# A change to a kernel

A Trainium2 kernel in Tile for eight cores. Each change is traced through the code before it is run; then its result is given, and at the end why.

## The inputs

From the reference program:

~~~python
kernel_name = 'mk_hybrid_d1_jaxref_r8_ac2b22'
~~~

The reference program's inputs, by name, type and shape, before any split over the cores:

~~~text
L0_attn_a_x: bfloat16 [4, 512, 128]
L0_attn_a_norm_weight: bfloat16 [128]
L0_attn_a_w_qkv: bfloat16 [384, 128]
L0_attn_a_temperature: bfloat16 [8, 1, 1]
L0_attn_a_w_out: bfloat16 [128, 128]
L0_attn_b_W_qkv: bfloat16 [128, 384]
L0_attn_b_b_qkv: bfloat16 [384]
L0_attn_b_W_proj: bfloat16 [128, 128]
L0_attn_b_b_proj: bfloat16 [128]
L0_ffn_router_w: bfloat16 [8, 128]
L0_ffn_actor_w1: bfloat16 [50, 128]
L0_ffn_actor_b1: bfloat16 [50]
L0_ffn_actor_w2: bfloat16 [6, 50]
L0_ffn_actor_b2: bfloat16 [6]
L0_ffn_gate_w: bfloat16 [8, 336, 128]
L0_ffn_up_w: bfloat16 [8, 336, 128]
L0_ffn_down_w: bfloat16 [8, 128, 336]
~~~

## The kernel

This version passes the check below.

~~~python
import math
from concourse import bass, mybir
from concourse.masks import make_identity
from concourse.replica_groups import *
from concourse.libnrt import *
dt = mybir.dt
A = mybir.AluOpType
F = mybir.ActivationFunctionType
AX = mybir.AxisListType
BF, H16, F32 = dt.bfloat16, dt.float16, dt.float32
GRP = [list(range(8))]
NEG = -1e30
SC = 8 ** -0.5
T1, T2, T3, T4 = -math.log(9.0), -math.log(3.0), math.log(0.85 / 0.15), math.log(19.0)
GS = 2.0 ** -9
def input_shard_spec():
    c8 = ("core_a", "core_b", "hbm")
    return {
        "L0_attn_a_x": (("core_a", "core_b"), None, None),
        "L0_ffn_gate_w": (c8, None, None),
        "L0_ffn_up_w": (c8, None, None),
        "L0_ffn_down_w": (c8, None, None),
    }
def popc(m):
    return bin(m).count("1")
WARM = {}
class Filled:
    def __init__(self, eng):
        self.eng, self.n, self.src = eng, 0, None
    def ahead(self):
        for _ in range(WARM.get(self.n, 0) if self.src else 0):
            ps, a = self.src
            self.eng.matmul(ps[:], lhsT=a[:], rhs=a[:], start=True, stop=True)
        self.n += 1
    def matmul(self, *a, **k):
        self.ahead()
        return self.eng.matmul(*a, **k)
    def transpose(self, *a, **k):
        self.ahead()
        return self.eng.transpose(*a, **k)
class Turn:
    def __init__(self, pool, n):
        self.pool, self.n, self.k = pool, n, 0
    def tile(self, shape, d, name):
        self.k += 1
        return self.pool.tile(shape, d, name=f"{name}{self.k % self.n}")
def kernel(tc, ins, outs):
    nc = tc.nc
    V, S, P, T = nc.vector, nc.scalar, nc.gpsimd, Filled(nc.tensor)
    xin = ins["L0_attn_a_x"]
    out = outs[0]
    ET = mybir.EngineType
    with tc.sbuf_pool(name="c", bufs=1) as c, tc.sbuf_pool(name="w", bufs=2) as w, \
            tc.psum_pool(name="pt", bufs=1) as pt, tc.psum_pool(name="pg", bufs=1) as pg, \
            tc.psum_pool(name="pu", bufs=1) as pu, \
            tc.psum_pool(name="pw", bufs=1) as pw, \
            tc.manual_schedule(engines={ET.PE, ET.Activation, ET.DVE, ET.Pool}):
        pt, pg, pu = Turn(pt, 3), Turn(pg, 2), Turn(pu, 2)
        def sb(shape, d, name):
            return c.tile(shape, d, name=name)
        x4 = sb([128, 4, 128], BF, "x4")
        gw = sb([112, 3, 128], BF, "gw")
        uw = sb([112, 3, 128], BF, "uw")
        dw = sb([128, 336], BF, "dw")
        wqkv = sb([128, 3, 128], BF, "wqkv")
        nwb = sb([128, 1], BF, "nwb")
        tpb = sb([128, 1], BF, "tpb")
        wo = sb([128, 128], BF, "wo")
        w1 = sb([50, 128], BF, "w1")
        rw = sb([8, 128], BF, "rw")
        w2 = sb([6, 50], BF, "w2")
        b1b = sb([128, 1], BF, "b1b")
        b2b = sb([1, 6], BF, "b2b")
        wb = sb([128, 3, 128], BF, "wb")
        wp = sb([128, 128], BF, "wp")
        bq3 = sb([128, 3], BF, "bq3")
        bp = sb([1, 128], BF, "bp")
        b1x = ins["L0_ffn_actor_b1"].rearrange("(p o) -> p o", o=1)
        tp = ins["L0_attn_a_temperature"].rearrange("h a b -> h (a b)")
        L = nc.sync.dma_start
        L(out=x4[:], in_=xin[0].rearrange("(p t) c -> p t c", t=4))
        nc.scalar.dma_start(out=gw[:], in_=ins["L0_ffn_gate_w"][0].rearrange("(p t) h -> p t h", t=3))
        L(out=uw[:], in_=ins["L0_ffn_up_w"][0].rearrange("(p t) h -> p t h", t=3))
        nc.scalar.dma_start(out=wqkv[:], in_=ins["L0_attn_a_w_qkv"].rearrange("(k p) c -> p k c", k=3))
        L(out=dw[:], in_=ins["L0_ffn_down_w"][0])
        L(out=nwb[:], in_=ins["L0_attn_a_norm_weight"].rearrange("(p o) -> p o", o=1))
        L(out=tpb[:], in_=tp.unsqueeze(1).to_broadcast([8, 16, 1]))
        L(out=wo[:], in_=ins["L0_attn_a_w_out"][:, :])
        L(out=w1[:], in_=ins["L0_ffn_actor_w1"][:, :])
        L(out=rw[:], in_=ins["L0_ffn_router_w"][:, :])
        P.memset(b1b[:], 8.0)
        L(out=b1b[0:50], in_=b1x)
        L(out=b1b[64:114], in_=b1x)
        L(out=w2[:], in_=ins["L0_ffn_actor_w2"][:, :])
        L(out=b2b[:], in_=ins["L0_ffn_actor_b2"].rearrange("(o p) -> o p", o=1))
        L(out=wb[:], in_=ins["L0_attn_b_W_qkv"].rearrange("d (k e) -> d k e", k=3))
        L(out=wp[:], in_=ins["L0_attn_b_W_proj"][:, :])
        L(out=bq3[:], in_=ins["L0_attn_b_b_qkv"].rearrange("(k p) -> p k", p=128))
        L(out=bp[:], in_=ins["L0_attn_b_b_proj"].rearrange("(o p) -> o p", o=1))
        hv = nc.vector.partition_id() % 2
        S.preload_act_table_set("natural_log_exp_and_others")
        idb = sb([128, 128], BF, "idb")
        make_identity(nc, idb[:])
        idh = sb([128, 128], H16, "idh")
        onesb = sb([128, 128], BF, "onesb")
        V.memset(onesb[:], 1.0)
        wps = pw.tile([128, 128], F32, name="wps")
        T.src = (wps, onesb)
        eps11 = sb([128, 1], F32, "eps11")
        V.memset(eps11[:], 1e-11)
        nT4 = sb([128, 1], F32, "nT4")
        V.memset(nT4[:], -T4)
        eps5 = sb([128, 1], F32, "eps5")
        V.memset(eps5[:], 1e-5)
        onesh = sb([128, 128], H16, "onesh")
        V.memset(onesh[:], 1.0)
        zrow = sb([1, 256], BF, "zrow")
        V.memset(zrow[:], 0.0)
        mhalf = sb([128, 2], F32, "mhalf")
        V.memset(mhalf[:], -0.5)
        w1p = sb([64, 128], BF, "w1p")
        V.memset(w1p[:], 0.0)
        w2n = sb([8, 64], F32, "w2n")
        V.memset(w2n[:], 0.0)
        b2c = sb([1, 8], F32, "b2c")
        V.memset(b2c[:], -1e4)
        pick = sb([1, 64], F32, "pick")
        V.memset(pick[:], 0.0)
        V.memset(pick[:, 50:51], 1.0 / 16)
        w2f = sb([128, 16], F32, "w2f")
        V.memset(w2f[:], 0.0)
        make_identity(nc, idh[:])
        blk = sb([8, 8, 16], BF, "blk")
        P.memset(blk[:], -NEG)
        P.affine_select(out=blk[:], in_=blk[:], compare_op=A.is_equal, fill=0.0, base=0,
                        pattern=[[-1, 8], [0, 16]], channel_multiplier=1)
        neg = sb([1, 128], BF, "neg")
        P.memset(neg[:], NEG)
        blk1 = sb([8, 128], BF, "blk1")
        P.memset(blk1[:], 1.0)
        P.affine_select(out=blk1[:], in_=blk1[:].rearrange("p (a b) -> p a b", a=8), compare_op=A.is_equal, fill=0.0, base=0,
                        pattern=[[-1, 8], [0, 16]], channel_multiplier=1)
        idf = sb([128, 128], F32, "idf")
        P.tensor_copy(out=idf[:], in_=idb[:])
        tri = sb([128, 2, 8, 8], F32, "tri")
        P.memset(tri[:], 0.0)
        for e in range(1, 8):
            P.memset(tri[:, :, e, 0:e], 1.0)
        after = sb([128, 2, 8, 8], F32, "after")
        for e in range(8):
            P.memset(after[:, :, e, :], (7.0 - e) / 8)
        myg = sb([128, 336], BF, "myg")
        myu = sb([128, 336], BF, "myu")
        myd = sb([112, 3, 128], BF, "myd")
        psg = pt.tile([128, 336], BF, name="tp")
        for t in range(3):
            T.transpose(psg[:, t * 112:(t + 1) * 112], gw[:, t, :], idb[:112, :112])
        psu = pt.tile([128, 336], BF, name="tp")
        for t in range(3):
            T.transpose(psu[:, t * 112:(t + 1) * 112], uw[:, t, :], idb[:112, :112])
        psd = pg.tile([112, 3, 128], BF, name="g")
        dw3 = dw[:].rearrange("h (p t) -> h t p", t=3)
        for t in range(3):
            T.transpose(psd[:, t, :], dw3[:, t, :], idb[:])
        psw = pu.tile([128, 3, 128], BF, name="u")
        for k in range(3):
            T.transpose(psw[:, k, :], wqkv[:, k, :], idb[:])
        mv = sb([128, 4, 2], F32, "mv")
        z = sb([128, 4, 128], H16, "z")
        rs = sb([128, 4], F32, "rs")
        st4 = sb([128, 4, 6], F32, "st4")
        for t in range(4):
            V.bn_stats(out=st4[:, t, :], in_=x4[:, t, :])
        for t in range(4):
            V.bn_aggr(out=mv[:, t, :], in_=st4[:, t, :])
        V.tensor_copy(out=myg[:], in_=psg[:])
        lnv = sb([128, 4], F32, "lnv")
        S.activation(out=lnv[:], in_=mv[:, :, 1], func=F.Ln, scale=1.0 + 1e-6, bias=eps11[:])
        S.activation(out=rs[:], in_=lnv[:], func=F.Exp, scale=-0.5)
        S.copy(out=myu[:], in_=psu[:])
        S.copy(out=myd[:], in_=psd[:])
        for t in range(4):
            V.tensor_scalar(out=z[:, t, :], in0=x4[:, t, :], scalar1=mv[:, t, 0:1], scalar2=rs[:, t:t + 1],
                            op0=A.subtract, op1=A.mult)
        nw = sb([128, 1], F32, "nw")
        P.tensor_copy(out=nw[:], in_=nwb[:])
        etmp = sb([128, 1], F32, "etmp")
        P.tensor_scalar(out=etmp[:], in0=tpb[:], scalar1=math.log(1.0 / GS), scalar2=None, op0=A.add)
        allg = sb([128, 8, 336], BF, "allg")
        allu = sb([128, 8, 336], BF, "allu")
        alld = sb([112, 8, 384], BF, "alld")
        with tc.collective(replica_groups=GRP, shared_outs=[allg[:], allu[:], alld[:]], sems=3) as cc:
            i1 = cc.remote_dma_broadcast_einops(allg[:], myg[:], remote_sem=cc.sems[0], repeat="R p f -> S p R f")
            P.tensor_copy(out=w1p[0:50, :], in_=w1[:])
            b1f = sb([128, 1], F32, "b1f")
            P.tensor_copy(out=b1f[:], in_=b1b[:])
            P.tensor_scalar(out=w2n[0:6, 0:50], in0=w2[:], scalar1=0.5, scalar2=None, op0=A.mult)
            P.tensor_copy(out=b2c[:, 0:6], in_=b2b[:])
            allx = [sb([128, 8, 128], BF, f"allx_{j}") for j in range(2)]
            for j in range(2):
                P.memset(allx[j][:], 0.0)
            idm = sb([128, 4, 128], BF, "idm")
            for i, cf in enumerate((2.0, 7.0, 5.0, 2.5)):
                P.tensor_scalar(out=idm[:, i, :], in0=idb[:], scalar1=cf, scalar2=None, op0=A.mult)
            bqb = sb([128, 2, 128], BF, "bqb")
            P.tensor_copy(out=bqb[:, 0, :], in_=bq3[:, 0:1].to_broadcast([128, 128]))
            P.tensor_copy(out=bqb[:, 1, :], in_=bq3[:, 2:3].to_broadcast([128, 128]))
            i2 = cc.remote_dma_broadcast_einops(allu[:], myu[:], remote_sem=cc.sems[1], repeat="R p f -> S p R f")
            i3 = cc.remote_dma_broadcast_einops(alld[:], myd[:].rearrange("p t h -> p (t h)"), remote_sem=cc.sems[2], repeat="R p f -> S p R f")
            cc.wait_inc(cc.sems[0], i1, acquire=[allg[:]])
            cc.wait_inc(cc.sems[1], i2, acquire=[allu[:]])
            cc.wait_inc(cc.sems[2], i3, acquire=[alld[:]])
        wT = sb([128, 3, 128], H16, "wT")
        wqkT = wT[:, 0:2, :].rearrange("p k o -> p (k o)")
        S.activation(out=wT[:], in_=psw[:], func=F.Copy, scale=nw[:])
        G = pg.tile([128, 128], F32, name="g")
        for t in range(4):
            T.matmul(G[:], lhsT=z[:, t, :], rhs=z[:, t, :], start=(t == 0), stop=(t == 3))
        zo = sb([128, 2, 128], H16, "zo")
        V.tensor_copy(out=zo[:].unsqueeze(2), in_=z[:].rearrange("p (j h) c -> p j h c", h=2)[:, :, bass.ds(hv, 1), :])
        Gs = sb([128, 128], H16, "Gs")
        V.tensor_scalar(out=Gs[:], in0=G[:], scalar1=GS, scalar2=None, op0=A.mult)
        xo = sb([128, 2, 128], BF, "xo")
        V.tensor_copy(out=xo[:].unsqueeze(2), in_=x4[:].rearrange("p (j h) c -> p j h c", h=2)[:, :, bass.ds(hv, 1), :])
        pso = pt.tile([128, 128], BF, name="tp")
        T.transpose(pso[:], wo[:], idb[:])
        pszo = pt.tile([128, 256], H16, name="tp")
        for j in range(2):
            T.transpose(pszo[:, j * 128:(j + 1) * 128], zo[:, j, :], idh[:])
        GW = pu.tile([128, 256], F32, name="u")
        T.matmul(GW[:], lhsT=Gs[:], rhs=wqkT, start=True, stop=True)
        zoT = sb([128, 256], H16, "zoT")
        S.copy(out=zoT[:], in_=pszo[:])
        prod = sb([128, 256], H16, "prod")
        V.tensor_tensor(out=prod[:], in0=GW[:], in1=wqkT, op=A.mult)
        gwk = sb([128, 128], H16, "gwk")
        S.copy(out=gwk[:], in_=GW[:, 128:256])
        NR = pg.tile([128, 130], F32, name="g")
        T.matmul(NR[:, 0:128], lhsT=onesh[:], rhs=prod[:, 128:256], start=True, stop=True)
        T.matmul(NR[:, 128:129], lhsT=prod[:, 0:128], rhs=onesh[:, 0:1], start=True, stop=True)
        SS = pu.tile([128, 128], F32, name="u")
        T.matmul(SS[:], lhsT=neg[:], rhs=onesb[0:1, :], start=True, stop=False)
        T.matmul(SS[:], lhsT=blk1[:], rhs=blk[:].rearrange("p a b -> p (a b)"), start=False, stop=False)
        T.matmul(SS[:], lhsT=wT[:, 0, :], rhs=gwk[:], start=False, stop=True)
        nrm = sb([128, 130], F32, "nrm")
        V.tensor_scalar(out=nrm[:, 0:129], in0=NR[:, 0:129], scalar1=1e-24 * GS, scalar2=None, op0=A.max)
        psv = pt.tile([128, 256], F32, name="tp")
        T.matmul(psv[:], lhsT=wT[:, 2, :], rhs=zoT[:], start=True, stop=True)
        S.activation(out=nrm[:, 0:129], in_=nrm[:, 0:129], func=F.Ln, scale=1.0 / GS)
        rk = sb([128, 128], F32, "rk")
        rq = sb([128, 1], F32, "rq")
        S.activation(out=rk[:], in_=nrm[:, 0:128], func=F.Exp, scale=-0.5)
        S.activation(out=rq[:], in_=nrm[:, 128:129], func=F.Exp, scale=-0.5, bias=etmp[:])
        woT = sb([128, 128], H16, "woT")
        S.copy(out=woT[:], in_=pso[:])
        lg = sb([128, 128], F32, "lg")
        mx = sb([128, 1], F32, "mx")
        V.tensor_tensor_reduce(out=lg[:], in0=SS[:], in1=rk[:], scale=1.0, scalar=-3e38, op0=A.mult, op1=A.max, accum_out=mx[:])
        nmx = sb([128, 1], F32, "nmx")
        V.tensor_scalar(out=nmx[:], in0=mx[:], scalar1=rq[:], scalar2=-1.0, op0=A.mult, op1=A.mult)
        at = sb([128, 128], F32, "at")
        sm = sb([128, 1], F32, "sm")
        vT = sb([128, 256], H16, "vT")
        S.copy(out=vT[:], in_=psv[:])
        S.activation(out=at[:], in_=lg[:], func=F.Exp, bias=nmx[:], scale=rq[:], accum_out=sm[:])
        psr = pt.tile([128, 72], BF, name="tp")
        T.transpose(psr[:, 0:64], w1p[:], idb[:64, :64])
        T.transpose(psr[:, 64:72], rw[:], idb[:8, :8])
        rwT = sb([128, 72], BF, "rwT")
        V.tensor_copy(out=rwT[:], in_=psr[:])
        V.reciprocal(out=sm[:], in_=sm[:])
        ath = sb([128, 128], H16, "ath")
        V.tensor_scalar(out=ath[:], in0=at[:], scalar1=sm[:], scalar2=None, op0=A.mult)
        ps2 = pt.tile([128, 8], F32, name="tp")
        for o in (0, 64):
            T.matmul(ps2[o:o + 64, :], lhsT=w2n[:], rhs=idf[0:8, 0:8], start=True, stop=False)
            T.matmul(ps2[o:o + 64, :], lhsT=pick[:], rhs=b2c[:], start=False, stop=True)
        V.tensor_copy(out=w2f[0:64, 0:8], in_=ps2[0:64, :])
        V.tensor_copy(out=w2f[64:128, 8:16], in_=ps2[64:128, :])
        Bp = pg.tile([128, 128], F32, name="g")
        T.matmul(Bp[:], lhsT=ath[:], rhs=woT[:], start=True, stop=True)
        Bh = sb([128, 128], H16, "Bh")
        V.tensor_copy(out=Bh[:], in_=Bp[:])
        x1 = [sb([128, 128], F32, f"x1_{j}") for j in range(2)]
        Y = [pu.tile([128, 128], F32, name="u") for _ in range(2)]
        for j in range(2):
            T.matmul(Y[j][:], lhsT=vT[:, j * 128:(j + 1) * 128], rhs=Bh[:], start=True, stop=True)
        def ln_rstd(x, n, j, act=False):
            m = sb([128, 2], F32, f"mv{n}{j}")
            st = sb([128, 6], F32, f"bst{n}{j}")
            v = sb([128, 1], F32, f"ve{n}{j}")
            r = sb([128, 1], F32, f"r{n}{j}")
            V.bn_stats(out=st[:], in_=x[:])
            V.bn_aggr(out=m[:], in_=st[:])
            if act:
                S.activation(out=v[:], in_=m[:, 1:2], func=F.Ln, bias=eps5[:])
                S.activation(out=r[:], in_=v[:], func=F.Exp, scale=-0.5)
            else:
                V.tensor_scalar(out=v[:], in0=m[:, 1:2], scalar1=1e-5, scalar2=None, op0=A.add)
                P.tensor_tensor(out=r[:], in0=v[:], in1=mhalf[:, 0:1], op=A.pow)
            return m, r
        def norm(out, x, mr):
            V.tensor_scalar(out=out[:], in0=x[:], scalar1=mr[0][:, 0:1], scalar2=mr[1][:], op0=A.subtract, op1=A.mult)
        BL = [(e, t) for e in range(8) for t in range(3)]
        class FFN:
            def __init__(f, n):
                f.n = n
                f.zf, f.zT, f.zL, f.psz = [None] * 2, [None] * 2, [None] * 2, [None] * 2
                f.g, f.u, f.uc, f.s = [[[None] * 6, [None] * 6] for _ in range(4)]
                f.h = [[None] * 6, [None] * 6]
                f.y = [[None] * 4, [None] * 4]
                f.pr = [[None] * 3, [None] * 3]
                f.O = [None] * 2
            def znorm(f, x, mr, j):
                f.zf_norm(x, mr, j)
                f.zt(j)
            def zf_norm(f, x, mr, j):
                f.zf[j] = sb([128, 128], F32, f"zf{f.n}{j}")
                norm(f.zf[j], x, mr)
            def zt(f, j):
                f.psz[j] = pt.tile([128, 128], F32, name="tp") if f.n == 1 else pg.tile([128, 128], F32, name="g")
                T.transpose(f.psz[j][:], f.zf[j][:], idf[:])
            def zevac(f, j):
                f.zT[j] = sb([128, 128], H16, f"zT{f.n}{j}")
                V.tensor_copy(out=f.zT[j][:], in_=f.psz[j][:])
            def zlow(f, j):
                f.zL[j] = sb([128, 128], H16, f"zL{f.n}{j}")
                V.tensor_tensor(out=f.zL[j][:], in0=f.psz[j][:], in1=f.zT[j][:], op=A.subtract)
            def gate(f, j, q):
                f.g[j][q] = pg.tile([128, 4, 128], F32, name="g")
                for i, (e, t) in enumerate(BL[4 * q:4 * q + 4]):
                    T.matmul(f.g[j][q][0:112, i, :], lhsT=allg[:, e, t * 112:(t + 1) * 112], rhs=f.zT[j][:], start=True, stop=True)
            def silu(f, j, q):
                f.s[j][q] = w.tile([112, 4, 128], H16, name=f"s{j}{q}")
                S.activation(out=f.s[j][q][:], in_=f.g[j][q][0:112], func=F.Silu)
            def up(f, j, q):
                f.u[j][q] = pu.tile([128, 4, 128], F32, name="u")
                for i, (e, t) in enumerate(BL[4 * q:4 * q + 4]):
                    T.matmul(f.u[j][q][0:112, i, :], lhsT=allu[:, e, t * 112:(t + 1) * 112], rhs=f.zT[j][:], start=True, stop=True)
            def uevac(f, j, q):
                f.uc[j][q] = w.tile([112, 4, 128], H16, name=f"uc{j}{q}")
                S.copy(out=f.uc[j][q][:], in_=f.u[j][q][0:112])
            def mul(f, j, q, eng, u):
                f.h[j][q] = w.tile([112, 4, 128], H16, name=f"h{j}{q}")
                eng.tensor_tensor(out=f.h[j][q][:], in0=f.s[j][q][:], in1=u, op=A.mult)
            def router(f):
                f.R = pg.tile([128, 144], F32, name="g")
                for j in range(2):
                    for src, a, b in ((f.zT[j], True, False), (f.zL[j], False, True)):
                        T.matmul(f.R[j * 64:(j + 1) * 64, 16:144], lhsT=rwT[:, 0:64], rhs=src[:], start=a, stop=b)
                for j in range(2):
                    for src, a, b in ((f.zT[j], True, False), (f.zL[j], False, True)):
                        T.matmul(f.R[:, j * 8:(j + 1) * 8], lhsT=src[:], rhs=rwT[:, 64:72], start=a, stop=b)
            def klm(f):
                f.KL = pg.tile([128, 2, 8], F32, name="g")
                T.matmul(f.KL[:].rearrange("p j k -> p (j k)"), lhsT=f.ge[:], rhs=w2f[:], start=True, stop=True)
            def router_steps(f):
                t = lambda n, sh, d=F32: w.tile(sh, d, name=n)
                f.a1, f.a2, f.th, f.ge = [t(n, [128, 128]) for n in ("a1", "a2", "th", "ge")]
                f.lgt, f.dd, f.den, f.ex, f.kx, f.km, f.rank = [t(n, [128, 2, 8]) for n in ("lgt", "dd", "den", "ex", "kx", "km", "rank")]
                f.lm, f.es, f.kf = [t(n, [128, 2]) for n in ("lm", "es", "kf")]
                f.ki = t("ki", [128, 2, 8], dt.uint32)
                f.cmp, f.cmq = t("cmp", [128, 2, 8, 8]), t("cmq", [128, 2, 8, 8])
                f.sc = sb([128, 2, 8], F32, f"sc{f.n}")
                bc = lambda x: x[:].unsqueeze(2).to_broadcast([128, 2, 8])
                other = f.lgt[:].unsqueeze(2).to_broadcast([128, 2, 8, 8])
                mine = f.lgt[:].unsqueeze(3).to_broadcast([128, 2, 8, 8])
                two = lambda g: [g(j) for j in range(2)]
                return {
                    "Rm": f.router,
                    "r1": lambda: V.tensor_scalar(out=f.a1[:], in0=f.R[:, 16:144], scalar1=b1f[:], scalar2=None, op0=A.add),
                    "r2": lambda: V.tensor_copy(out=f.lgt[:], in_=f.R[:, 0:16].rearrange("p (a b) -> p a b", a=2)),
                    "r3": lambda: V.tensor_tensor(out=f.a2[:], in0=f.a1[:], in1=f.a1[:], op=A.mult),
                    "r4": lambda: V.tensor_tensor(out=f.cmp[:], in0=other, in1=mine, op=A.is_ge),
                    "q1": lambda: P.tensor_tensor(out=f.cmp[:], in0=f.cmp[:], in1=tri[:], op=A.mult),
                    "q2": lambda: P.tensor_tensor(out=f.cmq[:], in0=f.cmp[:], in1=f.cmp[:].rearrange("p a e g -> p a g e"), op=A.subtract),
                    "q3": lambda: P.tensor_tensor(out=f.cmq[:], in0=f.cmq[:], in1=after[:], op=A.add),
                    "r5": lambda: V.reduce_max(out=f.lm[:], in_=f.lgt[:], axis=AX.X),
                    "r6": lambda: V.scalar_tensor_tensor(out=f.a2[:], in0=f.a2[:], scalar=1.0 / 0.044715, in1=f.a1[:], op0=A.add, op1=A.mult),
                    "r7": lambda: V.tensor_tensor(out=f.dd[:], in0=f.lgt[:], in1=bc(f.lm), op=A.subtract),
                    "t1": lambda: S.activation(out=f.th[:], in_=f.a2[:], func=F.Tanh, scale=0.044715 * math.sqrt(2.0 / math.pi)),
                    "t2": lambda: S.activation(out=f.dd[:], in_=f.dd[:], func=F.Tanh, scale=0.5),
                    "r8": lambda: V.scalar_tensor_tensor(out=f.ge[:], in0=f.th[:], scalar=1.0, in1=f.a1[:], op0=A.add, op1=A.mult),
                    "r9": lambda: V.tensor_scalar(out=f.den[:], in0=f.dd[:], scalar1=-1.0, scalar2=1.0, op0=A.mult, op1=A.add),
                    "r10": lambda: V.reciprocal(out=f.den[:], in_=f.den[:]),
                    "r11": lambda: V.scalar_tensor_tensor(out=f.ex[:], in0=f.dd[:], scalar=1.0, in1=f.den[:], op0=A.add, op1=A.mult),
                    "Kl": f.klm,
                    "r12": lambda: V.reduce_sum(out=f.es[:], in_=f.ex[:], axis=AX.X),
                    "r13": lambda: V.tensor_scalar(out=f.kx[:], in0=f.KL[:], scalar1=30.0, scalar2=-30.0, op0=A.min, op1=A.max),
                    "r14": lambda: V.reciprocal(out=f.es[:], in_=f.es[:]),
                    "r15": lambda: two(lambda j: V.max(out=f.km[:, j, :], in_=f.kx[:, j, :])),
                    "r16": lambda: two(lambda j: V.max_index(out=f.ki[:, j, :], in_max=f.km[:, j, :], in_values=f.kx[:, j, :])),
                    "r17": lambda: V.tensor_tensor(out=f.ex[:], in0=f.ex[:], in1=bc(f.es), op=A.mult),
                    "r18": lambda: V.tensor_copy(out=f.kf[:], in_=f.ki[:, :, 0]),
                    "r19": lambda: V.reduce_sum(out=f.rank[:], in_=f.cmq[:], axis=AX.X),
                    "r20": lambda: two(lambda j: V.scalar_tensor_tensor(out=f.sc[:, j, :], in0=f.rank[:, j, :], scalar=f.kf[:, j:j + 1],
                                                                       in1=f.ex[:, j, :], op0=A.is_le, op1=A.mult)),
                }
            GR = (((0, 4), (4, 8)), ((0, 4), (4, 6), (6, 7), (7, 8)))
            def down(f, j, q, part=(0, 4)):
                for i, (e, t) in enumerate(BL[4 * q:4 * q + 4]):
                    if not part[0] <= i < part[1]:
                        continue
                    k = next(i for i, (a, b) in enumerate(f.GR[j]) if a <= e < b)
                    a, b = f.GR[j][k]
                    if t == 0 and e == a:
                        f.y[j][k] = (pt, pt, pg, pu)[k].tile([128, b - a, 128], F32, name=("tp", "tp", "g", "u")[k])
                    T.matmul(f.y[j][k][:, e - a, :], lhsT=f.h[j][q][:, i, :], rhs=alld[:, e, t * 128:(t + 1) * 128],
                             start=(t == 0), stop=(t == 2))
            def weigh(f, j, k):
                a, b = f.GR[j][k]
                n = b - a
                f.pr[j][k] = w.tile([128, n, 128], H16, name=f"pr{k}")
                V.tensor_tensor(out=f.pr[j][k][:], in0=f.y[j][k][:], in1=f.sc[:, j, a:b].unsqueeze(2).to_broadcast([128, n, 128]), op=A.mult)
            def add(f, j, k):
                a, b = f.GR[j][k]
                if k == 0:
                    f.O[j] = pt.tile([128, 128], F32, name="tp")
                for i in range(b - a):
                    T.matmul(f.O[j][:], lhsT=idh[:], rhs=f.pr[j][k][:, i, :], start=(k == 0 and i == 0), stop=(k == 1 and i == b - a - 1))
            def act_weigh(f, e):
                if e == 4:
                    f.pr[1][1] = w.tile([128, 2, 128], H16, name="pr11")
                S.mul(out=f.pr[1][1][:, e - 4, :], in_=f.y[1][1][:, e - 4, :], mul=f.sc[:, 1, e:e + 1])
            def act_add(f, e):
                T.matmul(f.O[1][:], lhsT=idh[:], rhs=f.pr[1][1][:, e - 4, :], start=False, stop=(e == 5))
            def run(f, steps, hooks, xs, outs):
                xp = [None, None]
                def x_add(j):
                    xp[j] = outs[0] if j == 0 else w.tile([128, 128], F32, name="xo7")
                    V.tensor_tensor(out=xp[j][:], in0=xs[j][:], in1=f.O[j][:], op=A.add)
                def x_expert(e):
                    o = outs[1] if e == 7 else xp[1]
                    V.scalar_tensor_tensor(out=o[:], in0=f.y[1][e - 4][:, 0, :], scalar=f.sc[:, 1, e:e + 1], in1=xp[1][:], op0=A.mult, op1=A.add)
                ops = {"G": f.gate, "S": f.silu, "U": f.up, "C": f.uevac, "D": lambda j, q: f.down(j, q, (0, 1) if (j, q) == (1, 5) else (0, 4)), "Q": lambda j, q: f.down(j, q, (1, 4)), "W": f.weigh, "A": f.add, "E": f.zevac, "L": f.zlow,
                       "X": x_add, "z": x_expert, "w": f.act_weigh, "a": f.act_add,
                       "H": lambda j, q: f.mul(j, q, V, f.u[j][q][0:112]), "h": lambda j, q: f.mul(j, q, V, f.uc[j][q][:]),
                       "p": lambda j, q: f.mul(j, q, P, f.uc[j][q][:])}
                hooks = {**f.router_steps(), **hooks}
                for st in steps.split():
                    if st in hooks:
                        hooks[st]()
                    else:
                        ops[st[0]](*map(int, st[1:]))
        S.preload_act_table_set("silu_and_others")
        mrs = []
        for j in range(2):
            V.tensor_tensor(out=x1[j][:], in0=Y[j][:], in1=xo[:, j, :], op=A.add)
            mrs.append(ln_rstd(x1[j], "a", j))
        mr0, mr1 = mrs
        wbT = sb([128, 3, 128], BF, "wbT")
        AV = sb([128, 2, 128], H16, "AV")
        ub = sb([128, 3], F32, "ub")
        wqbk = sb([128, 1], H16, "wqbk")
        bvp = sb([128, 128], F32, "bvp")
        psb = pt.tile([128, 3, 128], BF, name="tp")
        for k in range(3):
            T.transpose(psb[:, k, :], wb[:, k, :], idb[:])
        S.copy(out=wbT[:], in_=psb[:])
        psF = pt.tile([128, 388], F32, name="tp")
        psA = psF[:, 132:388].rearrange("p (a b) -> p a b", a=2)
        T.matmul(psA[:, 0, :], lhsT=wbT[:, 0, :], rhs=wbT[:, 1, :], start=True, stop=True)
        T.matmul(psA[:, 1, :], lhsT=wbT[:, 2, :], rhs=wp[:], start=True, stop=True)
        psB = psF[:, 0:132]
        T.matmul(psB[:, 0:1], lhsT=wbT[:, 1, :], rhs=bq3[:, 0:1], start=True, stop=True)
        T.matmul(psB[:, 1:2], lhsT=wbT[:, 0, :], rhs=bq3[:, 1:2], start=True, stop=True)
        T.matmul(psB[:, 2:3], lhsT=bqb[:, 0, :], rhs=bq3[:, 1:2], start=True, stop=True)
        T.matmul(psB[:, 4:132], lhsT=bqb[:, 1, :], rhs=wp[:], start=True, stop=False)
        T.matmul(psB[:, 4:132], lhsT=onesb[0:1, :], rhs=bp[:], start=False, stop=True)
        f1 = FFN(1)
        f1.znorm(x1[0], mr0, 0)
        f1.znorm(x1[1], mr1, 1)
        S.copy(out=AV[:], in_=psA)
        S.copy(out=ub[:], in_=psB[:, 0:3])
        S.copy(out=wqbk[:], in_=psB[:, 1:2])
        S.copy(out=bvp[:], in_=psB[:, 4:132])
        x2 = [sb([128, 128], F32, f"x2_{j}") for j in range(2)]
        x2b = [sb([128, 128], F32, f"x2b_{j}") for j in range(2)]
        z3 = [sb([128, 128], H16, f"z3_{j}") for j in range(2)]
        zb = [sb([128, 128], H16, f"zb_{j}") for j in range(2)]
        zp = [sb([128, 128], H16, f"zp_{j}") for j in range(2)]
        qa = [sb([128, 128], H16, f"qa_{j}") for j in range(2)]
        cs8 = [sb([128, 1], F32, f"cs8_{j}") for j in range(2)]
        vv = sb([128, 4, 128], H16, "vv")
        xx = [sb([128, 4, 128], H16, f"xx_{j}") for j in range(2)]
        mrb = [None, None]
        def b_zt(j):
            f1.zps[j] = pg.tile([128, 128], H16, name="g")
            T.transpose(f1.zps[j][:], z3[j][:], idh[:])
        def b_x(j):
            with tc.collective(replica_groups=GRP, shared_outs=[zp[j][:]], sems=1, alternate_barrier_sems=True) as cc:
                for arm in tc.SwitchCoreId([ET.Pool], n=128):
                    me = arm.logical % 8
                    base = arm.logical - me
                    tgt = logical_to_physical_core_id(base + (me ^ 1))
                    pa = PhysicalAddress.from_phys(tgt, node_id=arm.pa.node_id)
                    mk = get_dma_mask_from_physical(arm.pa.phys, pa.phys)
                    cc.remote_dma(zp[j][:], zb[j][:], remote_sem=cc.sems[0], pid=pa.pnc, routing_id=pa.rid, dma_engine_mask=mk)
                cc.wait_inc(cc.sems[0], popc(mk), acquire=[zp[j][:]])
        f1.zps, f1.qps = [None] * 2, [None] * 2
        def ln_steps(x, n, j, pre):
            m = sb([128, 2], F32, f"mv{n}{j}")
            st = sb([128, 6], F32, f"bst{n}{j}")
            v = sb([128, 1], F32, f"ve{n}{j}")
            r = sb([128, 1], F32, f"r{n}{j}")
            return (m, r), {
                pre + "1": lambda: V.bn_stats(out=st[:], in_=x[:]),
                pre + "2": lambda: V.bn_aggr(out=m[:], in_=st[:]),
                pre + "3": lambda: V.tensor_scalar(out=v[:], in0=m[:, 1:2], scalar1=1e-5, scalar2=None, op0=A.add),
                pre + "4": lambda: P.tensor_tensor(out=r[:], in0=v[:], in1=mhalf[:, 0:1], op=A.pow),
            }
        def b_q(j):
            ps = pg.tile([128, 132], F32, name="g")
            T.matmul(ps[:, 0:128], lhsT=AV[:, 0, :], rhs=zb[j][:], start=True, stop=True)
            T.matmul(ps[:, 128:129], lhsT=zb[j][:], rhs=wqbk[:], start=True, stop=True)
            f1.qps[j] = ps
        def b_qs(j):
            S.activation(out=qa[j][:], in_=f1.qps[j][:, 0:128], func=F.Identity, bias=ub[:, 0:1])
        def b_qc(j):
            ps = f1.qps[j]
            V.tensor_scalar(out=cs8[j][:], in0=ps[:, 128:129], scalar1=ub[:, 2:3], scalar2=SC, op0=A.add, op1=A.mult)
        vps = [None] * 4
        def b_v(t, zz):
            vps[t] = pg.tile([128, 128], F32, name="g")
            T.matmul(vps[t][:], lhsT=zz[:], rhs=AV[:, 1, :], start=True, stop=True)
        def b_ve(t):
            S.copy(out=vv[:, t, :], in_=vps[t][:])
        PART = {"A": (0, 3), "B": (3, 4)}
        TH = ((T1, A.is_ge, 0.5, 0), (T2, A.is_ge, 0.0, 1), (T3, A.is_gt, 0.0, 2), (T4, A.is_gt, 0.0, 2))
        sp, ind, mp = {}, {}, {}
        x3 = [sb([128, 128], F32, f"x3_{j}") for j in range(2)]
        ff = [sb([128, 4, 128], F32, f"ff_{j}") for j in range(2)]
        fm = [sb([128, 2], F32, f"fm_{j}") for j in range(2)]
        pe = [sb([128, 4, 128], H16, f"pe_{j}") for j in range(2)]
        pT = [sb([128, 4, 128], H16, f"pT_{j}") for j in range(2)]
        ss = [sb([128, 1], F32, f"ss_{j}") for j in range(2)]
        pps, acs = [None] * 2, [None] * 2
        def b_s(j, p):
            a, b = PART[p]
            sp[j, p] = pg.tile([128, b - a, 128], F32, name="g")
            for t in range(a, b):
                T.matmul(sp[j, p][:, t - a, :], lhsT=qa[j][:], rhs=(zb if t % 2 == 0 else zp)[t // 2][:], start=True, stop=True)
        def b_k(j, p):
            a, b = PART[p]
            S.activation(out=xx[j][:, a:b, :], in_=sp[j, p][:], func=F.Identity, scale=SC, bias=cs8[j][:])
        def b_ind(j, p):
            a, b = PART[p]
            for i, (th, op, ad, im) in enumerate(TH[:3 if p == "A" else 4]):
                ind[j, p, i] = w.tile([128, b - a, 128], BF, name=f"ind{i}{p}")
                V.tensor_scalar(out=ind[j, p, i][:], in0=xx[j][:, a:b, :], scalar1=th, scalar2=ad + (1.25 if p == "A" and i == 0 else 0.0),
                                op0=op, op1=A.add)
        def b_sign(j):
            ind[j, "A", 3] = w.tile([128, 3, 128], BF, name="sign")
            S.activation(out=ind[j, "A", 3][:], in_=xx[j][:, 0:3, :], func=F.Sign, bias=nT4[:])
        def b_mm(j, p):
            a, b = PART[p]
            mp[j, p] = pu.tile([128, b - a, 128], F32, name="u") if p == "A" else pt.tile([128, b - a, 128], F32, name="tp")
            for i, (th, op, ad, im) in enumerate(TH):
                T.matmul(mp[j, p][:], lhsT=idm[:, 3 if (p, i) == ("A", 3) else im, :], rhs=ind[j, p, i][:], start=(i == 0), stop=(i == 3))
        def b_f(j, p):
            a, b = PART[p]
            V.tensor_tensor_reduce(out=ff[j][:, a:b, :], in0=mp[j, p][:], in1=xx[j][:, a:b, :], scale=1.0,
                                   scalar=-3e38 if p == "A" else fm[j][:, 0:1], op0=A.mult, op1=A.max,
                                   accum_out=fm[j][:, 0:1] if p == "A" else fm[j][:, 1:2])
        def b_max(j):
            V.tensor_scalar(out=fm[j][:, 1:2], in0=fm[j][:, 1:2], scalar1=-0.1, scalar2=None, op0=A.mult)
        def b_e(j):
            S.activation(out=pe[j][:], in_=ff[j][:], func=F.Exp, scale=0.1, bias=fm[j][:, 1:2], accum_out=ss[j][:])
        def b_t(j):
            pps[j] = pt.tile([128, 4, 128], H16, name="tp")
            for t in range(4):
                T.transpose(pps[j][:, t, :], pe[j][:, t, :], idh[:])
        def b_te(j):
            V.tensor_copy(out=pT[j][:], in_=pps[j][:])
            V.reciprocal(out=ss[j][:], in_=ss[j][:])
        def b_out(j):
            acs[j] = pt.tile([128, 128], F32, name="tp")
            for t in range(4):
                T.matmul(acs[j][:], lhsT=pT[j][:, t, :], rhs=vv[:, t, :], start=(t == 0), stop=(t == 3))
        def b_oe(j):
            V.scalar_tensor_tensor(out=x3[j][:], in0=acs[j][:], scalar=ss[j][:], in1=x2b[j][:], op0=A.mult, op1=A.add)
        f2 = FFN(2)
        mrb[0], lnb = ln_steps(x2[0], "b", 0, "B")
        mrb[1], ln1 = ln_steps(x2[1], "b", 1, "b")
        m20, ln2 = ln_steps(x3[0], "f2", 0, "n")
        l1, l1f = sb([128, 1], F32, "l1"), sb([128, 1], F32, "l1f")
        steps = {f"J{j}A": (lambda j=j: b_sign(j)) for j in range(2)}
        for j in range(2):
            for p in "AB":
                for k, fn in (("S", b_s), ("K", b_k), ("I", b_ind), ("M", b_mm), ("F", b_f)):
                    steps[f"{k}{j}{p}"] = lambda j=j, p=p, fn=fn: fn(j, p)
            for k, fn in (("V", b_max), ("e", b_e), ("T", b_t), ("Y", b_te), ("O", b_out), ("o", b_oe)):
                steps[f"{k}{j}"] = lambda j=j, fn=fn: fn(j)
        for t, zz in enumerate((zb[0], zp[0], zb[1], zp[1])):
            steps[f"Bv{t or ''}"] = lambda t=t, zz=zz: b_v(t, zz)
            steps[f"Bw{t or ''}"] = lambda t=t: b_ve(t)
        for j, pre in enumerate("Bb"):
            q = "1" if j else ""
            steps[pre + "5"] = lambda j=j: P.tensor_tensor(out=x2b[j][:], in0=x2[j][:], in1=bvp[:], op=A.add)
            steps[pre + "6"] = lambda j=j: norm(z3[j], x2[j], mrb[j])
            steps[pre + "7"] = lambda j=j: b_zt(j)
            steps[pre + "8"] = lambda j=j: V.tensor_copy(out=zb[j][:], in_=f1.zps[j][:])
            steps[pre + "9"] = lambda j=j: b_x(j)
            steps["Bq" + q] = lambda j=j: b_q(j)
            steps["Bs" + q] = lambda j=j: b_qs(j)
            steps["Bc" + q] = lambda j=j: b_qc(j)
        f1.run("E0 L0 G00 E1 G03 L1 U01 S00 U00 C01 Rm H00 S03 U02 r2 r1 G05 C02 r3 G01 S05 r6 U03 r4 U05 r5 t1 q1 H03 G10 S01 "
               "D00 q2 S10 r8 G02 h01 U04 q3 r7 H05 Kl S02 D01 t2 C04 r19 p02 G04 r13 r9 U10 r15 r10 G11 S04 r11 U11 r12 C10 "
               "r14 p04 G12 r17 r16 D02 S11 r18 D03 r20 U12 S12 H11 G13 p10 D04 C12 W00 D05 S13 U13 G14 W01 p12 U14 G15 S14 "
               "H13 A00 S15 A01 H14 D10 D11 X0 D12 D13 B1 B5 D14 B2 B3 U15 W10 B4 w4 H15 w5 A10 a4 pre a5 B6 D15 Q15 X1 B7 z6 "
               "B8 z7 B9 Bv Bq b1 Bw Bs b2 b3a Bc b5 Bv1 b3b b6 Bw1 b7 b8 b9 Bv2 S0A Bw2 K0A Bq1 Bs1 I0A S0B J0A Bc1 K0B S1A "
               "M0A I0B K1A M0B J1A I1A S1B Bv3 F0A K1B M1A Bw3 F0B V0 I1B e0 F1A M1B T0 F1B V1 Y0 e1 O0 T1 o0 Y1 n1 O1 n2 n3 "
               "o1 n4 pr2 n5 n6 ", {
            **lnb, **ln1, **ln2, **steps,
            "b3a": lambda: S.activation(out=l1[:], in_=mrb[1][0][:, 1:2], func=F.Ln, bias=eps5[:]),
            "b3b": lambda: S.activation(out=mrb[1][1][:], in_=l1[:], func=F.Exp, scale=-0.5),
            "n3": lambda: S.activation(out=l1f[:], in_=m20[0][:, 1:2], func=F.Ln, bias=eps5[:]),
            "n4": lambda: S.activation(out=m20[1][:], in_=l1f[:], func=F.Exp, scale=-0.5),
            "pre": lambda: S.preload_act_table_set("natural_log_exp_and_others"),
            "pr2": lambda: S.preload_act_table_set("silu_and_others"),
            "n5": lambda: f2.zf_norm(x3[0], m20, 0), "n6": lambda: f2.zt(0),
        }, x1, x2)
        x4o = [sb([128, 128], BF, f"x4o_{j}") for j in range(2)]
        ov = out.rearrange("b (p j h) c -> p j b (h c)", h=2, j=2)
        def fin(j):
            with tc.collective(replica_groups=GRP, shared_outs=[allx[j][:]], sems=1, alternate_barrier_sems=True) as cc:
                for arm in tc.SwitchCoreId([ET.Pool], n=128):
                    me = arm.logical % 8
                    base = arm.logical - me
                    pa = PhysicalAddress.from_phys(logical_to_physical_core_id(base), node_id=arm.pa.node_id)
                    if me == 0:
                        tot = 0
                        for r in range(1, 8):
                            tot += popc(get_dma_mask_from_physical(logical_to_physical_core_id(base + r), pa.phys))
                        cc.wait_entry_barrier(synchronizes=[allx[j][:]])
                        cc.wait_inc(cc.sems[0], tot, acquire=[allx[j][:]])
                    else:
                        mk = get_dma_mask_from_physical(arm.pa.phys, pa.phys)
                        cc.remote_dma(allx[j][:, me, :], x4o[j][:], remote_sem=cc.sems[0], pid=pa.pnc, routing_id=pa.rid, dma_engine_mask=mk)
            nc.sync.dma_start(out=ov[:, j, 0, 0:128], in_=x4o[j][:])
            ax = allx[j][:].rearrange("p (b h) c -> p b (h c)", h=2)
            nc.sync.dma_start(out=ov[:, j, 1:4], in_=ax[:, 1:4])
            (nc.sync if j == 0 else nc.scalar).dma_start(out=ov[:, j, 0, 128:256], in_=ax[:, 0, 128:256])
        mr1, ln1 = ln_steps(x3[1], "f2", 1, "N")
        f2.run("E0 N1 U02 N2 G00 N3 L0 N4 G01 C02 U00 S00 U01 N5 S01 H00 N6 C01 G02 E1 D00 L1 S02 U12 h01 Rm C12 p02 G03 U04 "
               "r2 r4 U03 S03 r1 D01 r5 C04 G05 q1 r7 r3 D02 r6 t2 q2 S05 U10 H03 G04 q3 C10 G10 r9 r10 D03 S04 r19 U05 r11 "
               "U11 r12 t1 r14 p04 G11 S10 r17 r8 H05 S11 Kl p10 r13 U14 r15 G12 r16 D04 r18 H11 S12 D05 G13 r20 p12 U13 S13 "
               "W01 G14 D10 G15 S14 W00 D11 S15 D12 H13 A00 A01 H14 D13 X0 fin D14 W10 U15 w4 H15 A10 w5 a4 a5 D15 Q15 X1 z6 "
               "z7 ", {
            **ln1,
            "N5": lambda: f2.zf_norm(x3[1], mr1, 1), "N6": lambda: f2.zt(1),
            "fin": lambda: fin(0),
        }, x3, x4o)
        fin(1)
~~~

## The check

Each version is built for the chip and then run in the instruction-level simulator with its race detector on. The run must end, and the outputs must be finite and agree with the reference within bounds. A version can fail by a data race, a semaphore race, a deadlock, NaN or inf, wrong values, a read of memory that it has not written, or a refusal by the build. The simulator fills memory that was never written with NaN and refuses most reads of bytes that still belong to an earlier tile. Tile gives a tile its slot at its first write; tiles of one tag take their slots in the order in which the code first writes them, while other ready work may be reordered; a deadlock over slots is found when the kernel is built.

## Change 1, to the kernel above

~~~diff
--- before.py
+++ after.py
@@ -173,12 +173,11 @@
             V.bn_stats(out=st4[:, t, :], in_=x4[:, t, :])
         for t in range(4):
             V.bn_aggr(out=mv[:, t, :], in_=st4[:, t, :])
-        V.tensor_copy(out=myg[:], in_=psg[:])
         lnv = sb([128, 4], F32, "lnv")
         S.activation(out=lnv[:], in_=mv[:, :, 1], func=F.Ln, scale=1.0 + 1e-6, bias=eps11[:])
         S.activation(out=rs[:], in_=lnv[:], func=F.Exp, scale=-0.5)
+        S.copy(out=myg[:], in_=psg[:])
         S.copy(out=myu[:], in_=psu[:])
-        S.copy(out=myd[:], in_=psd[:])
         for t in range(4):
             V.tensor_scalar(out=z[:, t, :], in0=x4[:, t, :], scalar1=mv[:, t, 0:1], scalar2=rs[:, t:t + 1],
                             op0=A.subtract, op1=A.mult)
@@ -186,6 +185,10 @@
         P.tensor_copy(out=nw[:], in_=nwb[:])
         etmp = sb([128, 1], F32, "etmp")
         P.tensor_scalar(out=etmp[:], in0=tpb[:], scalar1=math.log(1.0 / GS), scalar2=None, op0=A.add)
+        wT = sb([128, 3, 128], H16, "wT")
+        wqkT = wT[:, 0:2, :].rearrange("p k o -> p (k o)")
+        S.activation(out=wT[:], in_=psw[:], func=F.Copy, scale=nw[:])
+        S.copy(out=myd[:], in_=psd[:])
         allg = sb([128, 8, 336], BF, "allg")
         allu = sb([128, 8, 336], BF, "allu")
         alld = sb([112, 8, 384], BF, "alld")
@@ -210,9 +213,6 @@
             cc.wait_inc(cc.sems[0], i1, acquire=[allg[:]])
             cc.wait_inc(cc.sems[1], i2, acquire=[allu[:]])
             cc.wait_inc(cc.sems[2], i3, acquire=[alld[:]])
-        wT = sb([128, 3, 128], H16, "wT")
-        wqkT = wT[:, 0:2, :].rearrange("p k o -> p (k o)")
-        S.activation(out=wT[:], in_=psw[:], func=F.Copy, scale=nw[:])
         G = pg.tile([128, 128], F32, name="g")
         for t in range(4):
             T.matmul(G[:], lhsT=z[:, t, :], rhs=z[:, t, :], start=(t == 0), stop=(t == 3))
@@ -299,6 +299,17 @@
                 V.tensor_scalar(out=v[:], in0=m[:, 1:2], scalar1=1e-5, scalar2=None, op0=A.add)
                 P.tensor_tensor(out=r[:], in0=v[:], in1=mhalf[:, 0:1], op=A.pow)
             return m, r
+        def ln_steps(x, n, j, pre):
+            m = sb([128, 2], F32, f"mv{n}{j}")
+            st = sb([128, 6], F32, f"bst{n}{j}")
+            v = sb([128, 1], F32, f"ve{n}{j}")
+            r = sb([128, 1], F32, f"r{n}{j}")
+            return (m, r), {
+                pre + "1": lambda: V.bn_stats(out=st[:], in_=x[:]),
+                pre + "2": lambda: V.bn_aggr(out=m[:], in_=st[:]),
+                pre + "3": lambda: V.tensor_scalar(out=v[:], in0=m[:, 1:2], scalar1=1e-5, scalar2=None, op0=A.add),
+                pre + "4": lambda: P.tensor_tensor(out=r[:], in0=v[:], in1=mhalf[:, 0:1], op=A.pow),
+            }
         def norm(out, x, mr):
             V.tensor_scalar(out=out[:], in0=x[:], scalar1=mr[0][:, 0:1], scalar2=mr[1][:], op0=A.subtract, op1=A.mult)
         BL = [(e, t) for e in range(8) for t in range(3)]
@@ -443,11 +454,18 @@
                     else:
                         ops[st[0]](*map(int, st[1:]))
         S.preload_act_table_set("silu_and_others")
-        mrs = []
+        mrs, lna = zip(*[ln_steps(x1[j], "a", j, "a") for j in range(2)])
         for j in range(2):
             V.tensor_tensor(out=x1[j][:], in0=Y[j][:], in1=xo[:, j, :], op=A.add)
-            mrs.append(ln_rstd(x1[j], "a", j))
-        mr0, mr1 = mrs
+            lna[j]["a1"]()
+            lna[j]["a2"]()
+            if j == 0:
+                lna[0]["a3"]()
+                lna[0]["a4"]()
+        f1 = FFN(1)
+        f1.zf_norm(x1[0], mrs[0], 0)
+        lna[1]["a3"]()
+        lna[1]["a4"]()
         wbT = sb([128, 3, 128], BF, "wbT")
         AV = sb([128, 2, 128], H16, "AV")
         ub = sb([128, 3], F32, "ub")
@@ -467,9 +485,7 @@
         T.matmul(psB[:, 2:3], lhsT=bqb[:, 0, :], rhs=bq3[:, 1:2], start=True, stop=True)
         T.matmul(psB[:, 4:132], lhsT=bqb[:, 1, :], rhs=wp[:], start=True, stop=False)
         T.matmul(psB[:, 4:132], lhsT=onesb[0:1, :], rhs=bp[:], start=False, stop=True)
-        f1 = FFN(1)
-        f1.znorm(x1[0], mr0, 0)
-        f1.znorm(x1[1], mr1, 1)
+        f1.zt(0)
         S.copy(out=AV[:], in_=psA)
         S.copy(out=ub[:], in_=psB[:, 0:3])
         S.copy(out=wqbk[:], in_=psB[:, 1:2])
@@ -498,17 +514,6 @@
                     cc.remote_dma(zp[j][:], zb[j][:], remote_sem=cc.sems[0], pid=pa.pnc, routing_id=pa.rid, dma_engine_mask=mk)
                 cc.wait_inc(cc.sems[0], popc(mk), acquire=[zp[j][:]])
         f1.zps, f1.qps = [None] * 2, [None] * 2
-        def ln_steps(x, n, j, pre):
-            m = sb([128, 2], F32, f"mv{n}{j}")
-            st = sb([128, 6], F32, f"bst{n}{j}")
-            v = sb([128, 1], F32, f"ve{n}{j}")
-            r = sb([128, 1], F32, f"r{n}{j}")
-            return (m, r), {
-                pre + "1": lambda: V.bn_stats(out=st[:], in_=x[:]),
-                pre + "2": lambda: V.bn_aggr(out=m[:], in_=st[:]),
-                pre + "3": lambda: V.tensor_scalar(out=v[:], in0=m[:, 1:2], scalar1=1e-5, scalar2=None, op0=A.add),
-                pre + "4": lambda: P.tensor_tensor(out=r[:], in0=v[:], in1=mhalf[:, 0:1], op=A.pow),
-            }
         def b_q(j):
             ps = pg.tile([128, 132], F32, name="g")
             T.matmul(ps[:, 0:128], lhsT=AV[:, 0, :], rhs=zb[j][:], start=True, stop=True)
@@ -604,18 +609,19 @@
             steps["Bq" + q] = lambda j=j: b_q(j)
             steps["Bs" + q] = lambda j=j: b_qs(j)
             steps["Bc" + q] = lambda j=j: b_qc(j)
-        f1.run("E0 L0 G00 E1 G03 L1 U01 S00 U00 C01 Rm H00 S03 U02 r2 r1 G05 C02 r3 G01 S05 r6 U03 r4 U05 r5 t1 q1 H03 G10 S01 "
-               "D00 q2 S10 r8 G02 h01 U04 q3 r7 H05 Kl S02 D01 t2 C04 r19 p02 G04 r13 r9 U10 r15 r10 G11 S04 r11 U11 r12 C10 "
-               "r14 p04 G12 r17 r16 D02 S11 r18 D03 r20 U12 S12 H11 G13 p10 D04 C12 W00 D05 S13 U13 G14 W01 p12 U14 G15 S14 "
-               "H13 A00 S15 A01 H14 D10 D11 X0 D12 D13 B1 B5 D14 B2 B3 U15 W10 B4 w4 H15 w5 A10 a4 pre a5 B6 D15 Q15 X1 B7 z6 "
-               "B8 z7 B9 Bv Bq b1 Bw Bs b2 b3a Bc b5 Bv1 b3b b6 Bw1 b7 b8 b9 Bv2 S0A Bw2 K0A Bq1 Bs1 I0A S0B J0A Bc1 K0B S1A "
-               "M0A I0B K1A M0B J1A I1A S1B Bv3 F0A K1B M1A Bw3 F0B V0 I1B e0 F1A M1B T0 F1B V1 Y0 e1 O0 T1 o0 Y1 n1 O1 n2 n3 "
-               "o1 n4 pr2 n5 n6 ", {
+        f1.run("E0 Za G00 Zb E1 L1 G05 L0 U01 S00 U00 C01 Rm H00 S05 U02 r2 D00 r5 r4 C02 G03 r1 q1 U05 r3 G02 S03 q2 r6 U03 "
+               "H05 S02 G01 q3 H03 t1 p02 G04 S01 U12 r8 S04 h01 Kl U04 r7 C12 r19 G11 r13 r15 t2 D01 C04 r9 U11 r16 r10 G10 "
+               "S11 p04 r11 D02 r18 r12 U10 S10 r14 r17 G14 r20 D03 C10 H11 G12 S14 D04 p10 W00 D05 S12 G13 W01 U14 G15 S13 "
+               "p12 U13 H14 A00 S15 A01 H13 D10 D11 X0 D12 B1 B5 D13 B2 D14 B3 W10 U15 B4 w4 H15 w5 A10 a4 pre a5 B6 D15 Q15 "
+               "X1 B7 z6 B8 z7 B9 Bv Bq b1 Bw Bs b2 b3a Bc b5 Bv1 b3b b6 Bw1 b7 b8 b9 Bq1 S0A Bs1 K0A Bc1 S0B J0A I0A S1A K0B "
+               "M0A K1A I0B J1A I1A M0B S1B Bv2 F0A M1A K1B Bw2 F0B V0 I1B Bv3 e0 F1A M1B Bw3 T0 F1B V1 Y0 e1 O0 T1 o0 Y1 n1 "
+               "O1 n2 n3 o1 n4 pr2 n5 n6 ", {
             **lnb, **ln1, **ln2, **steps,
             "b3a": lambda: S.activation(out=l1[:], in_=mrb[1][0][:, 1:2], func=F.Ln, bias=eps5[:]),
             "b3b": lambda: S.activation(out=mrb[1][1][:], in_=l1[:], func=F.Exp, scale=-0.5),
             "n3": lambda: S.activation(out=l1f[:], in_=m20[0][:, 1:2], func=F.Ln, bias=eps5[:]),
             "n4": lambda: S.activation(out=m20[1][:], in_=l1f[:], func=F.Exp, scale=-0.5),
+            "Za": lambda: f1.zf_norm(x1[1], mrs[1], 1), "Zb": lambda: f1.zt(1),
             "pre": lambda: S.preload_act_table_set("natural_log_exp_and_others"),
             "pr2": lambda: S.preload_act_table_set("silu_and_others"),
             "n5": lambda: f2.zf_norm(x3[0], m20, 0), "n6": lambda: f2.zt(0),
~~~

### Trace

1. Hunks in order.
   - Setup: the `myg` evacuation moves from DVE to ACT. The `myd` copy moves after `wT`, whose allocation and ACT write move ahead of the collective.
   - `ln_steps` is defined earlier, and its old copy is deleted.
   - The x1 norm: `ln_rstd` gives way to `ln_steps` with keys a1..a4. `f1 = FFN(1)` and `zf_norm` for j=0 come before the `psb` block.
   - After the `psF` matmuls only `f1.zt(0)` remains. j=1 becomes the hooks `Za` and `Zb`.
   - The step string of `f1.run` is reordered, which touches tags tp0-2, g0-1, u0-1 and the Bv/Bq/S order.

2. Setup on ACT. The queue now holds lnv, rs, myg, myu, wT, myd. `wT` reads `psw` (written by PE transposes above) and `nw`, written by `P.tensor_copy(out=nw[:], in_=nwb[:])`, also printed above. Can Pool be waiting on ACT before `nw`? Pool's earlier items are memsets, selects and `idf`; none reads an ACT result. `myg` and `myd` are read by the broadcasts `i1` and `i3`, printed later. Each copy is PSUM bf16 to SBUF bf16, and ScalarE may read PSUM at any dtype, as the Trainium skill's PSUM page states. No cycle arises.

3. The slots those reads release: `NR` (pg k=3, g1) follows `psd` (k=1), whose reader is the `myd` copy. `SS` (pu k=3, u1) follows `psw`, whose reader is `wT`. `pszo` (pt k=4, tp1) follows `psg`, now read on ACT. All readers are printed before the new writers.

4. New names. `mrs, lna = zip(*[...])` gives two tuples; `mrs[0]` is `(m, r)`, the shape `norm` indexes. Keys "a1".."a4" exist because pre is "a". Do they shadow the step `a4` of the run string? `lna` is not put into the hooks dict, so `a4` falls to `ops["a"]`, which is `act_add(4)`. `Za` and `Zb` are hooks and match first. `mr1` is reassigned before `f2.run` uses it, and `mr0` has no remaining user. `ln_steps` needs `sb`, `V`, `P`, `mhalf`, all defined above. The arithmetic equals the `act=False` branch of `ln_rstd`.

5. Order of j=1's data: the x1[1] add, a1, a2, a3 on DVE, a4 on Pool, then `Za` (DVE), `Zb` (PE), `E1`, `L1`. `G00` between them reads only zT[0] from `E0`. The string reads "E0 Za G00 Zb E1 L1 G05 L0", so each producer precedes its reader.

6. The pt turns. After setup k=8 `psb` tp2, k=9 `psF` tp0, k=10 psz[0] tp1, k=11 psz[1] tp2 at `Zb`; `psb` was read by the `wbT` copy. Is a pt tile taken between? E0, Za and G00 take none.
   - k=12 at D00 is tp0; `psF`'s four ACT copies come before the run.
   - D03 is tp1 (E0, L0 done). A00 is tp2 (E1, L1 done). D10 is tp0 after W00. D13 is tp1 after W01. A10 is tp2 after X0.
   - M0B is tp0 after W10; M1B is tp1 after w4 and w5; T0 is tp2 after X1; O0 after F0B; T1 after F1B; O1 after Y0. Every reader is earlier in the list.

7. The pg turns, starting at k=5 on g1: G00, G05(g0), Rm(g1, after S00), G03(g0, after S05), G02(g1). Does `R` still have a reader pending at G02? "r2 D00 r5 r4 C02 G03 r1 q1 U05 r3 G02" places r1 and r2 first.
   - Then G01(g0, after S03), G04(g1, S02), Kl(g0, S01), G11(g1, S04), G10(g0, after r13), G14(g1, S11), G12(g0, S10), G13(g1, S14), G15(g0, S12).
   - D14 takes y[1][2] on g1 after S13. B7 g0 after S15, Bv g1 after z6, Bq g0 after B8, Bv1 g1 after Bw, b7 g0 after Bs and Bc.
   - Changed tail: Bq1 g1 after Bw1; S0A g0 after b8; S0B g1 after Bs1 and Bc1; S1A g0 after K0A; S1B g1 after K0B; Bv2 g0 after K1A; Bv3 g1 after K1B; n6 g0 after Bw2. The count before `f2` is unchanged, so its parity is too.

8. The pu turns from k=6, u0: U01, U00(u1), U02(u0 after C01), U05(u1 after H00), U03(u0 after C02), U12(u1 after H05), U04(u0 after H03), U11(u1 after C12), U10(u0 after C04), U14(u1 after H11), U13(u0 after C10), U15(u1 after H14), Q15's y[1][3] (u0 after H13), M0A(u1 after H15), M1A(u0 after z7). In the string H03 stands before U04, and H14 before U15.

9. Products before `down`: h01 needs C01 and S01, both earlier; D01 follows it. p02 after C02 and S02, p04 after C04 and S04, p10 after C10 and S10, p12 after C12 and S12. H13 follows S13 and U13, then D13. D00 sits early, after H00. Groups in one y bank stay consecutive: D00 leaves e=1 open with start, and D01 closes it before any other start there. The skill says a second `first_mm` clears another open group's bits; e=1 t=0 starts after e=0 has closed.

10. Router chain: Rm, r2, r5, r4, r1, q1, r3, q2, r6, q3, t1, r8, Kl, r7, r19, r13, r15, t2, r9, r16, r10, r11, r18, r12, r14, r17, r20. lm (r5) precedes r7; dd goes r7, t2, r9; cmq goes q3, r19; W00 follows r20. Both L steps precede Rm. The cross-engine reads are tile accesses, so Tile orders them.

11. Attention tail: S0A reads qa[0], zb[0], zp[0], zb[1], available after Bs, B8, B9, b8. Bs1 precedes S1A. K0A needs cs8[0] (Bc), K1A needs cs8[1] (Bc1). M0A follows I0A and J0A; M0B follows I0B; M1A follows I1A and J1A; M1B follows I1B. F0A precedes F0B, then V0, e0. Is `vv` complete before O0? Bw, Bw1, Bw2, Bw3 are all listed before O0. S0B and Bv3 need zp[1], acquired in b9.

12. Space: each moved tile keeps its name and shape, so growth is nil. Collective order (broadcast, B9, b9, fin) is as printed before.

13. Weighing: every dependence and every slot release points backward in emission order, so no queue can wait on a later item. The riskiest new access is `Zb` writing psz[1] into tp2 inside the run; `S.copy(out=wbT[:], in_=psb[:])` closes it. The forecast is a pass.

Verdict before the run: it passes the check (chance of passing: 91 in 100).

### Result

The version passed the check.

## Why change 1 passed

A near version read memory that it had not written, or went out of bounds:

~~~text
concourse.bass_interp.WorkerFailure: Worker process crashed during simulation: 1 (exit code 1), 3 (exit code 1), 5 (exit code 1), 7 (exit code 1), 8 (exit code 1)
Worker 1 raised RuntimeError: Attempt to read data for sbuf tensor myd_219 (id: 45) accessed memory that's uninitialized
(The other workers' errors are in this exception's `raised`, and on stderr.)
~~~

From that version to this one:

~~~diff
--- before.py
+++ after.py
@@ -186,4 +186,8 @@
         etmp = sb([128, 1], F32, "etmp")
         P.tensor_scalar(out=etmp[:], in0=tpb[:], scalar1=math.log(1.0 / GS), scalar2=None, op0=A.add)
+        wT = sb([128, 3, 128], H16, "wT")
+        wqkT = wT[:, 0:2, :].rearrange("p k o -> p (k o)")
+        S.activation(out=wT[:], in_=psw[:], func=F.Copy, scale=nw[:])
+        S.copy(out=myd[:], in_=psd[:])
         allg = sb([128, 8, 336], BF, "allg")
         allu = sb([128, 8, 336], BF, "allu")
@@ -210,8 +214,4 @@
             cc.wait_inc(cc.sems[1], i2, acquire=[allu[:]])
             cc.wait_inc(cc.sems[2], i3, acquire=[alld[:]])
-        wT = sb([128, 3, 128], H16, "wT")
-        wqkT = wT[:, 0:2, :].rearrange("p k o -> p (k o)")
-        S.activation(out=wT[:], in_=psw[:], func=F.Copy, scale=nw[:])
-        S.copy(out=myd[:], in_=psd[:])
         G = pg.tile([128, 128], F32, name="g")
         for t in range(4):
~~~

The pass rests most on where `S.copy(out=myd[:], in_=psd[:])` stands. The change moves it from beside the `myu` copy to after the new place of the `wT` activation, still ahead of the collective. Inside that block `i3 = cc.remote_dma_broadcast_einops(alld[:], myd[:]...)` reads `myd`.

The near version had the copy after the whole block, after `cc.wait_inc(cc.sems[2], i3, acquire=[alld[:]])`. There the code states the read of `myd` before its only write, so the dependency tracking had no earlier write to order the read after. Its run ended with "Attempt to read data for sbuf tensor myd_219" and "accessed memory that's uninitialized". The message names the tensor but not the reader. The reader is the `i3` send, since nothing else in the kernel reads `myd`.

The deciding rule is in the code and the message: the bytes a collective sends must be written earlier in the traced order. Moving `wT` alone would not matter, because every reader of `wT` and `wqkT` stands after the block in both versions. In the passing kernel before the change, the copy beside `myu` already stood ahead of the block. That the chip would send stale bytes is likely, not run.

The trace in hindsight. The forecast was right. The decisive check is the clause in step 2 that the broadcasts `i1` and `i3` read `myg` and `myd` later than the copies are printed; it closes what the near version broke. Step 13 instead calls `Zb` the riskiest access, and no run showed a fault there.

A recount of the three PSUM turns agrees: tags run tp2 for `psz[1]`, g1 for `G00`, u0 for `U01`, and through to g0 for `n6`, each after its reader. The run settles the slot order, the reordered router chain and the attention tail as far as the simulator checks them; it says nothing about the chip.

To carry over. When a copy that fills a broadcast's source buffer is moved across a collective block, check that the copy still stands before the send that reads it, not merely before the buffer's consumers after the block.
